# A change to a kernel

A Trainium2 kernel in raw Bass. Each change is traced through the code before it is run; then its result is given, and at the end why.

## The inputs

From the reference program:

~~~python
kernel_name = 'mk_pixart_seq_d2_seqx_r4_45ae61'
~~~

The reference program's inputs, by name, type and shape:

~~~text
x: float32 [64, 128, 256]
ctx_768: float32 [64, 128, 192]
cond_1024: float32 [64, 256]
L0_xcond_ln1_w: float32 [256]
L0_xcond_ln1_b: float32 [256]
L0_xcond_ln2_w: float32 [256]
L0_xcond_ln2_b: float32 [256]
L0_xcond_ln3_w: float32 [256]
L0_xcond_ln3_b: float32 [256]
L0_xcond_Wqkv: float32 [256, 768]
L0_xcond_bqkv: float32 [768]
L0_xcond_Wos: float32 [256, 256]
L0_xcond_bos: float32 [256]
L0_xcond_Wq: float32 [256, 256]
L0_xcond_bq: float32 [256]
L0_xcond_Wk: float32 [192, 256]
L0_xcond_bk: float32 [256]
L0_xcond_Wv: float32 [192, 256]
L0_xcond_bv: float32 [256]
L0_xcond_Woc: float32 [256, 256]
L0_xcond_boc: float32 [256]
L0_xcond_W1: float32 [256, 1024]
L0_xcond_b1: float32 [1024]
L0_xcond_W2: float32 [1024, 256]
L0_xcond_b2: float32 [256]
L0_xcond_Wmod: float32 [256, 1536]
L0_xcond_bmod: float32 [1536]
L1_xcond_ln1_w: float32 [256]
L1_xcond_ln1_b: float32 [256]
L1_xcond_g1_w: float32 [256, 256]
L1_xcond_g1_b: float32 [256]
L1_xcond_b1_w: float32 [256, 256]
L1_xcond_b1_b: float32 [256]
L1_xcond_ln2_w: float32 [256]
L1_xcond_ln2_b: float32 [256]
L1_xcond_g2_w: float32 [256, 256]
L1_xcond_g2_b: float32 [256]
L1_xcond_b2_w: float32 [256, 256]
L1_xcond_b2_b: float32 [256]
L1_xcond_sa_wq: float32 [256, 1024]
L1_xcond_sa_wkv: float32 [256, 2048]
L1_xcond_sa_wo: float32 [1024, 256]
L1_xcond_sa_bo: float32 [256]
L1_xcond_ca_lnc_w: float32 [192]
L1_xcond_ca_lnc_b: float32 [192]
L1_xcond_ca_wq: float32 [256, 1024]
L1_xcond_ca_wkv: float32 [192, 2048]
L1_xcond_ca_wo: float32 [1024, 256]
L1_xcond_ca_bo: float32 [256]
L1_xcond_ff_w1: float32 [256, 1024]
L1_xcond_ff_b1: float32 [1024]
L1_xcond_ff_w2: float32 [1024, 256]
L1_xcond_ff_b2: float32 [256]
~~~

## The kernel

This version passes the check below. Parts that the changes do not touch are left out, as marked.

~~~python
import concourse.bass as bass
from concourse import mybir
from concourse.alu_op_type import AluOpType as ALU
from collections import defaultdict, namedtuple
from contextlib import ExitStack
F = mybir.dt.float32
R = mybir.dt.float32r
ACT = mybir.ActivationFunctionType
AX = mybir.AxisListType.X
NB, T, D, CD = 64, 128, 256, 192
G = 4
NG = NB // G
NX = 4
NSTG = 3
NH = 3
NP0, NPT0 = 5, 6
NP1, NPT1 = 4, 4
CONTEXT = ("Wk", "Wv", "ck", "cv")
L0 = "L0_xcond_"
L1 = "L1_xcond_"
KIND = "aafbbf"
STEP = {"a": 16, "b": 16, "f": 8}
SET = (0, 1, 2, 3, 3, 4)
CROSS = (1, 4)
ATT = {0: 0, 1: 1, 3: 2, 4: 3}
FFN = {2: 0, 5: 1}
WFF = {2: ("W1", "W2", "b1"), 5: ("f1", "f2", "ff_b1")}
T0 = {0: 45}
END = {}
for _p in range(6):
    END[_p] = T0[_p] + STEP[KIND[_p]] * NG
    T0[_p + 1] = END[_p] + {1: 4, 2: 3, 4: 4}.get(_p, 0)
FIRST, LAST = T0[0] - 45, END[5] + 20
Tile = namedtuple("Tile", "n p a g b u")
# ... lines 35 to 38 left out
PLANS = (
# ... lines 40 to 45 left out
W = {}
# ... lines 47 to 51 left out
SOURCE = {k: L0 + k for k in ("Wqkv", "Wos", "Wq", "Wk", "Wv", "Woc", "W1", "W2")}
SOURCE.update(sq=L1 + "sa_wq", so=L1 + "sa_wo", cq=L1 + "ca_wq", co=L1 + "ca_wo", f1=L1 + "ff_w1", f2=L1 + "ff_w2")
PAIRED = {"sk": (L1 + "sa_wkv", 0), "sv": (L1 + "sa_wkv", 1024), "ck": (L1 + "ca_wkv", 0), "cv": (L1 + "ca_wkv", 1024)}
ROWS = {}
_n = 0
for _key, _r in [(L0 + k, 2) for k in ("ln1_w", "ln2_w", "ln3_w", "ln1_b", "ln2_b", "ln3_b")] + [
        (L1 + k, 2) for k in ("ln1_w", "ln2_w", "ln1_b", "ln2_b", "g1_b", "g2_b", "b1_b", "b2_b")] + [
        ("bqk", 4), ("bq", 2), ("bk", 2), ("b1", 8), ("ff_b1", 8), ("bmod", 12)]:
    ROWS[_key] = _n
    _n += _r
class Queue:
    def __init__(self, e):
        self.e, self.seen = e, {}
    def wait_ge(self, sem, value):
        if value > self.seen.get(sem.name, 0):
            self.seen[sem.name] = value
            self.e.wait_ge(sem, value)
class Banks:
    def __init__(self):
        self.at, self.back, self.turn = {}, {}, defaultdict(int)
    def add(self, use, banks, sem, value):
        bank = banks[self.turn[banks] % len(banks)]
        self.turn[banks] += 1
        self.at[use] = bank, self.back.get(bank, (sem, 0))
        self.back[bank] = (sem, value)
    def bank(self, use):
        return self.at[use][0]
    def free(self, use):
        return self.at[use][1]
class Ring:
    def __init__(self, size):
        self.size, self.at, self.back = size, {}, []
    def add(self, use, sem, value):
        self.at[use] = len(self.back)
        self.back.append((sem, value))
    def slot(self, use):
        return self.at[use] % self.size
    def free(self, use):
        k = self.at[use] - self.size
        return self.back[k] if k >= 0 else (self.back[0][0], 0)
def schedule():
    at = defaultdict(list)
    n = unit = 0
    for p, kind in enumerate(KIND):
        for g in range(NG):
            tg = T0[p] + STEP[kind] * g
            at["load_x", tg - {"a": 40, "b": 17, "f": 14}[kind]].append((p, g))
            norm = tg - {"a": 26, "b": 10, "f": 8}[kind]
# ... lines 100 to 130 left out
            if kind == "f":
                for j in range(8):
                    at["up", tg + j].append((p, g, j))
                    at["down", tg + j + 2].append((p, g, j))
                continue
            if kind == "a":
                for j in range(2):
# ... lines 138 to 143 left out
            if kind == "b":
                for j in range(8):
# ... lines 146 to 156 left out
                    unit += 1
                continue
            for b in range(G):
                tb = tg + 4 * b
# ... lines 161 to 171 left out
    e2, e3, e4 = END[2], END[3], END[4]
    chunks = [(T0[0] - 20, "Wqkv", 0), (T0[0] - 20, "Wqkv", 1)]
    for i, key in enumerate(("Wos", "Wq", "Wk", "Wv", "Woc")):
        chunks.append((T0[0] + 1 + 2 * i, key, 0))
    e1 = END[1]
    chunks += [(e1 - 17, "W1", 0), (e1 - 13, "W1", 1), (e1 - 2, "W2", 0), (e1 - 1, "W2", 1)]
    for i, (key, c) in enumerate((("sq", 0), ("sq", 1), ("sk", 0), ("sk", 1))):
# ... lines 179 to 183 left out
    for w, (tick, key, c) in enumerate(chunks):
# ... lines 185 to 188 left out
def build(nc, a, out):
    ctx = ExitStack()
    with ctx:
        def sb(name, shape, dt=F, stack=ctx):
            return stack.enter_context(nc.sbuf_tensor(name, shape, dt))
        def sem(name):
            return ctx.enter_context(nc.semaphore("s_" + name))
        STG = [sb(f"STG{i}", [128, 1024]) for i in range(NSTG)]
        WH = sb("WH", [128, 8192], R)
        WL = sb("WL", [128, 8192], R)
        X = [sb(f"X{i}", [128, G, D]) for i in range(NX)]
        Z = sb("Z", [128, G, D])
        HF = [sb(f"HF{i}", [128, 2, 512]) for i in range(2)]
        HH = [sb(f"HH{i}", [128, 2, 512], R) for i in range(NH)]
        HL = [sb(f"HL{i}", [128, 2, 512], R) for i in range(NH)]
        NM = [sb(f"NM{i}", [128, 8]) for i in range(2)]
        NM0 = [sb(f"NM0_{i}", [128, 8]) for i in range(3)]
        RL = [sb(f"RL{i}", [128, 4]) for i in range(NP0)]
        ST = [sb(f"ST{i}", [128, G, 6]) for i in range(2)]
        MV = [sb(f"MV{i}", [128, G, 2]) for i in range(2)]
        VE = [sb(f"VE{i}", [128, G]) for i in range(2)]
        RS = [sb(f"RS{i}", [128, G]) for i in range(2)]
        CST, CMV, CVE, CRS = (sb(k, s) for k, s in (("CST", [128, G, 6]), ("CMV", [128, G, 2]), ("CVE", [128, G]), ("CRS", [128, G])))
        MODS = sb("MODS", [128, 5, 2, NB])
        MODB = sb("MODB", [128, 5, 2, NB])
        ID = sb("ID", [128, 128])
        MASK = sb("MASK", [128, 2])
        ROPE = sb("ROPE", [128, 4, 128])
        COL = sb("COL", [128, 64])
        CCOL = sb("CCOL", [128, 4])
        MH = sb("MH", [128, G])
        TB = sb("TB", [128, 4, D])
        before, soft, gated, spare, first, second = (ExitStack() for _ in range(6))
        with before:
            PRO = sb("PRO", [128, 8192], stack=before)
        with soft:
            PR = [sb(f"PR{i}", [128, 512], stack=soft) for i in range(NP0)]
            PT = [sb(f"PT{i}", [128, 512], stack=soft) for i in range(NPT0)]
        with gated:
            GF = [sb(f"GF{i}", [128, 512], stack=gated) for i in range(3)]
            GL = [sb("GL0", [128, 512], R, stack=gated)]
            sb("HOLE0", [128, 512], stack=gated)
            GL += [sb(f"GL{i}", [128, 512], R, stack=gated) for i in (1, 2)]
            GH = [sb(f"GH{i}", [128, 512], R, stack=gated) for i in range(2)]
            sb("HOLE1", [128, 512], stack=gated)
            GH += [sb("GH2", [128, 512], R, stack=gated)]
        with spare:
            sb("PR_L1", [128, 512 * NP1], stack=spare)
            SW = [sb("SW0", [128, 512], stack=spare)]
# ... lines 238 to 240 left out
        CX = sb("CX", [128, G, 256])
        with first:
            OH = [sb(f"OH{i}", [128, 2, 128], R, stack=first) for i in range(3)]
            OL = [sb(f"OL{i}", [128, 2, 128], R, stack=first) for i in range(3)]
            AH = [sb(f"AH{i}", [128, 2, 512], R, stack=first) for i in range(2)]
            AL = [sb(f"AL{i}", [128, 2, 512], R, stack=first) for i in range(2)]
            V = [sb(f"V{i}", [128, 512], stack=first) for i in range(3)]
            ONES = sb("ONES", [128, 512], R, stack=first)
            BK = sb("BK", [128, 2, 256], R, stack=first)
        with second:
            QT = [sb(f"QT{i}", [128, 512], stack=second) for i in range(3)]
            KT = [sb(f"KT{i}", [128, 512], stack=second) for i in range(3)]
            SN = [sb(f"SN{i}", [128, 512], stack=second) for i in range(2)]
            OH1 = [sb(f"OH1{i}", [128, 4, 128], R, stack=second) for i in range(2)]
            OL1 = [sb(f"OL1{i}", [128, 4, 128], R, stack=second) for i in range(2)]
            ZR = sb("ZR", [128, 128], R, stack=second)
            V1 = [sb(f"V1{i}", [128, 512], stack=second) for i in range(8)]
        KBH, KBL = ([w[:, 4096 + 2048 * i:6144 + 2048 * i].rearrange("p (c e n) -> p c e n", c=2, e=2) for i in range(2)] for w in (WH, WL))
        BANKS = ctx.enter_context(nc.psum_tensor("BANKS", [128, 8, 512], F))
        PS = [BANKS[:, i, :] for i in range(8)]
        SCR = nc.dram_tensor("x_scratch", [NB, T, D], F, kind="Internal").ap()
        ROWB = PRO[0:64, 7424:7552]
        CROWB = PRO[0:4, 7552:7680]
        BKF = PRO[0:1, 7680:8192].rearrange("p (i n) -> p i n", i=2)
        CND = PRO[0:NB, 5120:5376]
        SIG = PRO[0:NB, 5376:5632]
        SIL = PRO[0:NB, 5632:5888]
        SLT = PRO[:, 5888:6016].rearrange("p (c b) -> p c b", c=2)
        CNT = PRO[:, 6016:6144].rearrange("p (c b) -> p c b", c=2)
        MOD = PRO[:, 6144:6144 + 20 * NB].rearrange("p (m b) -> p m b", m=20)
        s_ident, s_mask, s_rope, s_rows, s_crows, s_cond, s_wmod, s_wgb, s_bkin = (
            sem(k) for k in ("ident", "mask", "rope_in", "rows", "crows", "cond", "wmod", "wgb", "bkin"))
        s_tb = [sem(f"tb{p}") for p in range(6)]
        s_xin = [sem(f"xin{i}") for i in range(NX)]
        s_xout = [sem(f"xout{i}") for i in range(NX)]
        s_cin = sem("cin")
        s_win = [sem(f"win{i}") for i in range(NSTG)]
        s_pro_t, s_col, s_silu, s_sil, s_slt, s_mod_mm, s_mod, s_mods, s_half, s_vzero, s_bkz, s_bk = (
            sem(k) for k in ("pro_t", "col", "silu", "sil", "slt", "mod_mm", "mod", "mods", "half", "vzero", "bkz", "bk"))
        s_whi, s_wlo = sem("whi"), sem("wlo")
        s_st, s_mv, s_ve, s_rs, s_z = (sem(k) for k in ("st", "mv", "ve", "rs", "z"))
        s_cst, s_cmv, s_cve, s_crs, s_cz = (sem(k) for k in ("cst", "cmv", "cve", "crs", "cz"))
        s_turn, s_hf, s_hh, s_hl, s_hm = (sem(k) for k in ("turn", "hf", "hh", "hl", "hm"))
        s_bias, s_res = sem("bias"), sem("res")
        s_q, s_ah, s_al, s_k, s_kbh, s_kbl, s_v, s_vd = (sem(k) for k in ("q", "ah", "al", "k", "kbh", "kbl", "v", "vd"))
        s_s0, s_nm0, s_s, s_nm, s_exp, s_rl, s_nrm, s_t, s_pt_a, s_pt_d, s_pv0, s_pv = (
            sem(k) for k in ("s0", "nm0", "s", "nm", "exp", "rl", "nrm", "t", "pt_a", "pt_d", "pv0", "pv"))
        s_oh, s_ol, s_y = sem("oh"), sem("ol"), sem("y")
        s_qk, s_rt, s_zz, s_v1, s_va, s_zr = (sem(k) for k in ("qk", "rt", "zz", "v1", "va", "zr"))
        s_sw = [sem(f"sw{i}") for i in range(2)]
        s_up, s_gf, s_gh, s_gl, s_dn = (sem(k) for k in ("up", "gf", "gh", "gl", "dn"))
        at, chunks = schedule()
        ticks = range(FIRST, LAST)
        NL0 = 2 * 16 * NG
        def xq(p, g):
            return NG * p + g
        def cq(p, g):
            return (NG if p == 4 else 0) + g
        def npr(t):
            k = t.n % NL0
            return (k % NP1, k - NP1) if t.n >= NL0 else (k % NP0, k - NP0)
        def npt(t):
            k = t.n % NL0
            return (k % NPT1, k - NPT1) if t.n >= NL0 else (k % NPT0, k - NPT0)
        def pt_done(t):
            if t.n >= NL0:
                return s_pt_a, NL0 // 4 + t.n - NL0 + 1
            return (s_pt_a, t.n // 4 + 1) if t.u == 3 else (s_pt_d, 3 * (t.n // 4) + t.u + 1)
        def o_use(x):
            return NL0 // 4 + x.i
        def ffj(p, g, j):
            return 8 * (NG * FFN[p] + g) + j
        arrived, came = {}, [0] * NSTG
        for w, (_, key, c) in enumerate(chunks):
            came[w % NSTG] += 16 * {"Wk": 3, "Wv": 3, "ck": 1 + c, "cv": 1 + c}.get(key, 1)
            arrived[w] = came[w % NSTG]
        w_ready = {}
        for w, (_, key, c) in enumerate(chunks):
# ... lines 319 to 334 left out
        def v_use(p, g, m):
            return 8 * (NG * (ATT[p] - 2) + g) + m
        hid, hparts = Ring(NH), {}
        tp = Banks()
        UP, TWO, THREE, FOUR = (0, 1), (4, 5), (0, 1, 4), (4, 5, 6, 7)
        for tick in ticks:
# ... lines 341 to 349 left out
        for tick in ticks:
# ... lines 351 to 373 left out
            for stage in ("turn", "c_turn"):
                for x in at[stage, tick]:
                    hparts[stage, x] = len(hparts)
                    tp.add((stage, x), FOUR if x.p < 2 else THREE if KIND[x.p] == "b" else TWO, s_hf, len(hparts))
            for x in at["out", tick]:
                if x.j == 0:
# ... lines 380 to 382 left out
                tp.add(("up", p, g, j), UP, s_gf, ffj(p, g, j) + 1)
            for p, g, j in at["down", tick]:
                if j == 0:
                    for b in range(G):
                        tp.add(("down", p, g, b), ((2, 3, 6, 7)[b],), s_res, 4 * xq(p, g) + b + 1)
        def h_of(p, g, context=False):
            return hid.at[context, p, g], hid.slot((context, p, g))
        def wview(buf, key):
            off, rows, c, n = W[key]
            return buf[0:rows, off:off + c * n].rearrange("p (c n) -> p c n", c=c)
        def col(name, j=0):
            return COL[:, ROWS[name] + j:ROWS[name] + j + 1]
        def wchunk(key, c):
            off, rows, cc, n = W[key]
            size = 768 if key == "Wqkv" else 1024
            return rows, size * c, min(size, cc * n - size * c), off + size * c
        block = ctx.enter_context(nc.Block())
        @block.sync
        def _(e):
            q = Queue(e)
            e.dma_start(ID[:, :], a["c_ident"]).then_inc(s_ident, 16)
            for key, r in ROWS.items():
                src = {"bqk": a[L0 + "bqkv"][0:512], "bq": a[L0 + "bq"], "bk": a[L0 + "bk"], "b1": a[L0 + "b1"],
                       "ff_b1": a[L1 + "ff_b1"], "bmod": a[L0 + "bmod"]}
                v = src[key] if key in src else a[key]
                n = {"bqk": 4, "b1": 8, "ff_b1": 8, "bmod": 12}.get(key, 2)
                e.dma_start(ROWB[r:r + n, :], v.rearrange("(r c) -> r c", c=128)).then_inc(s_rows, 16)
            for r, key in ((0, L1 + "ca_lnc_w"), (2, L1 + "ca_lnc_b")):
                e.dma_start(CROWB[r:r + 1, :], a[key][0:128].unsqueeze(0)).then_inc(s_crows, 16)
                for i in range(2):
                    e.dma_start(CROWB[r + 1:r + 2, 64 * i:64 * i + 64], a[key][128:CD].unsqueeze(0)).then_inc(s_crows, 16)
            e.dma_start(CND, a["cond_1024"]).then_inc(s_cond, 16)
            e.dma_start(PRO[:, 0:3072].rearrange("p (c n) -> p c n", c=2),
                        a[L0 + "Wmod"].rearrange("(c p) n -> p c n", p=128)).then_inc(s_wmod, 16)
            def biases(p):
                names = {0: (L0 + "bos", None), 1: (L0 + "boc", L0 + "bv"), 2: (L0 + "b2",), 3: (L1 + "sa_bo",), 4: (L1 + "ca_bo",),
                         5: (L1 + "ff_b2",)}[p]
                for i, key in enumerate(names):
                    v = a[L0 + "bqkv"][512:768] if key is None else a[key]
                    if p > 1:
                        q.wait_ge(s_bias, 64 * (p - 1))
                    e.dma_start(TB[:, 2 * (p % 2) + i, :], v.partition_broadcast(128)).then_inc(s_tb[p], 16)
            for tick in ticks:
                for p, g in at["load_x", tick]:
                    u = xq(p, g)
                    src = a["x"] if p == 0 else SCR
                    q.wait_ge(s_xout[u % NX], 16 * (u // NX))
                    e.dma_start(X[u % NX][:, :, :], src[G * g:G * g + G].rearrange("b t d -> t b d")).then_inc(s_xin[u % NX], 16)
                if tick == FIRST + 7:
                    for i, k in enumerate(("g1_w", "g2_w", "b1_w", "b2_w")):
                        e.dma_start(PRO[:, 3072 + 512 * i:3584 + 512 * i].rearrange("p (c n) -> p c n", c=2),
                                    a[L1 + k].rearrange("(c p) n -> p c n", p=128)).then_inc(s_wgb, 16)
                    e.dma_start(MASK[:, :], a["c_mask"]).then_inc(s_mask, 16)
                    e.dma_start(BKF[:, 0, :], a[L0 + "bqkv"][256:512].unsqueeze(0)).then_inc(s_bkin, 16)
                    e.dma_start(BKF[:, 1, :], a[L0 + "bk"].unsqueeze(0)).then_inc(s_bkin, 16)
                    e.dma_start(ROPE[:, :, :], a["c_rope"]).then_inc(s_rope, 16)
                for p in range(6):
                    if tick == T0[p] - 17:
                        biases(p)
                for w, key, c in at["w_load", tick]:
                    rows, lo, m, _ = wchunk(key, c)
                    off, _, cc, n = W[key]
                    q.wait_ge(s_wlo, w - NSTG + 1)
                    stage, ready = STG[w % NSTG], s_win[w % NSTG]
                    if key in ("sk", "sv"):
                        name, k0 = PAIRED[key]
                        e.dma_start(stage[:, 0:m], a[name][128 * c:128 * c + 128, k0:k0 + m]).then_inc(ready, 16)
                    elif key in ("ck", "cv"):
# ... lines 451 to 453 left out
                        else:
                            e.dma_start(stage[0:64, 0:m], a[name][128:CD, k0:k0 + m]).then_inc(ready, 16)
                            e.dma_start(stage[64:128, 0:m], a[name][128:CD, k0:k0 + m]).then_inc(ready, 16)
                    elif key in CONTEXT:
                        e.dma_start(stage[:, 0:n], a[SOURCE[key]][0:128, :]).then_inc(ready, 16)
                        e.dma_start(stage[0:64, n:2 * n], a[SOURCE[key]][128:CD, :]).then_inc(ready, 16)
                        e.dma_start(stage[64:128, n:2 * n], a[SOURCE[key]][128:CD, :]).then_inc(ready, 16)
                    elif n >= 768:
                        c0, k0 = divmod(lo, n)
                        src = a[SOURCE[key]].rearrange("(c p) n -> p c n", p=rows)[:, c0, k0:k0 + m]
                        e.dma_start(stage[0:rows, 0:m], src).then_inc(ready, 16)
                    else:
                        c0, c1 = lo // n, (lo + m) // n
                        src = a[SOURCE[key]].rearrange("(c p) n -> p c n", p=rows)[:, c0:c1, :]
                        e.dma_start(stage[0:rows, 0:m].rearrange("p (c n) -> p c n", n=n), src).then_inc(ready, 16)
                for p, g in at["load_c", tick]:
                    u = cq(p, g)
                    if u:
                        pp, gg = (4, g - 1) if p == 4 and g else (1, (u - 1) % NG)
                        q.wait_ge(s_turn, hparts["c_turn", Part(pp, gg, 1, 0)] + 1)
                    src = a["ctx_768"][G * g:G * g + G].rearrange("b t d -> t b d")
                    e.dma_start(CX[:, :, 0:CD], src).then_inc(s_cin, 16)
                    e.dma_start(CX[:, :, CD:256], src[:, :, 128:CD]).then_inc(s_cin, 16)
                for w, stage in enumerate(("q1", "k1")):
                    for x in at[stage, tick]:
# ... lines 479 to 494 left out
        def _(e):
            q = Queue(e)
            def three(o, pieces, first=True, last=True):
                n = len(pieces)
                for i, (lh, ll, rh, rl) in enumerate(pieces):
                    e.matmul(o, lh, rh, start=first and i == 0, stop=False)
                    e.matmul(o, lh, rl, start=False, stop=False)
                    made = e.matmul(o, ll, rh, start=False, stop=last and i == n - 1)
                return made
            def project_t(key, col0, h, bank, first=True):
                wh, wl = wview(WH, key), wview(WL, key)
                s = slice(col0, col0 + 128)
                if key not in CONTEXT:
                    return three(bank[:, :], [(wh[:, c, s], wl[:, c, s], HH[h][:, c, :], HL[h][:, c, :]) for c in range(2)], first)
                three(bank[:, :], [(wh[:, 0, s], wl[:, 0, s], HH[h][:, 0, :], HL[h][:, 0, :])], first, False)
                e.matmul(bank[:, :], wh[:, 1, s], HH[h][:, 1, :], start=False, stop=False)
                return e.matmul(bank[:, :], wl[:, 1, s], HH[h][:, 1, :], start=False, stop=True)
            def project(key, col0, width, h, b, bank):
                wh, wl = wview(WH, key), wview(WL, key)
                s, cols = slice(128 * b, 128 * b + 128), slice(col0, col0 + width)
                o = bank[:, 0:width]
                if key not in CONTEXT:
                    return three(o, [(HH[h][:, c, s], HL[h][:, c, s], wh[:, c, cols], wl[:, c, cols]) for c in range(2)])
                three(o, [(HH[h][:, 0, s], HL[h][:, 0, s], wh[:, 0, cols], wl[:, 0, cols])], True, False)
                e.matmul(o, HH[h][:, 1, s], wh[:, 1, cols], start=False, stop=False)
                return e.matmul(o, HH[h][:, 1, s], wl[:, 1, cols], start=False, stop=True)
            def modulation(sets, done):
                for s in sets:
                    for m in (range(4 * s, 4 * s + 4) if s < 3 else [12 + 2 * (s - 3) + i for i in (0, 1, 4, 5)]):
                        if m < 12:
                            ls = [PRO[:, 1536 * c + 128 * m:1536 * c + 128 * m + 128] for c in range(2)]
                            rhs = SLT
                            q.wait_ge(s_wmod, 16)
                        else:
                            k, j = divmod(m - 12, 2)
                            ls = [PRO[:, 3072 + 512 * k + 256 * c + 128 * j:3072 + 512 * k + 256 * c + 128 * j + 128] for c in range(2)]
                            rhs = CNT
                            q.wait_ge(s_wgb, 64)
                        bank = PS[done % 4]
                        q.wait_ge(s_mod, done - 3)
                        e.matmul(bank[:, 0:NB], ls[0], rhs[:, 0, :], start=True, stop=False)
                        e.matmul(bank[:, 0:NB], ls[1], rhs[:, 1, :], start=False, stop=True).then_inc(s_mod_mm, 1)
                        done += 1
            q.wait_ge(s_ident, 16)
            q.wait_ge(s_rows, 16 * len(ROWS))
            q.wait_ge(s_crows, 96)
            e.transpose(PS[4][:, 0:64], ROWB, ID[0:64, 0:64])
            e.transpose(PS[4][:, 64:68], CROWB, ID[0:4, 0:4]).then_inc(s_pro_t, 1)
            q.wait_ge(s_sil, 1)
            for c in range(2):
                e.transpose(PS[5][:, 64 * c:64 * c + 64], SIL[:, 128 * c:128 * c + 128], ID[0:64, 0:64])
                made = e.transpose(PS[5][:, 128 + 64 * c:192 + 64 * c], CND[:, 128 * c:128 * c + 128], ID[0:64, 0:64])
            made.then_inc(s_pro_t, 1)
            q.wait_ge(s_slt, 1)
            modulation([0], 0)
            for tick in ticks:
                if tick == T0[0] - 6:
                    modulation([1, 2, 3, 4], 4)
                for x in at["scores0", tick]:
                    ga = xq(x.p, x.g)
                    s = slice(128 * x.b, 128 * x.b + 128)
                    q.wait_ge(s_mod, 20)
                    q.wait_ge(s_al, 2 * ga + 2)
                    q.wait_ge(s_kbl, 2 * ga + 2)
                    q.wait_ge(s_exp, 4 * (4 * ga + x.b) + 2 * x.h - 2)
                    for c in range(2):
                        for k, (qt, kt) in enumerate(((AH, KBH), (AH, KBL), (AL, KBH))):
                            for r in (2 * x.h, 2 * x.h + 1):
                                rows = slice(32 * r, 32 * r + 32)
                                made = e.matmul(PS[r][:, 256 * c:256 * c + 256].rearrange("p (e n) -> p e n", e=2), qt[ga % 2][rows, c, s],
                                                kt[ga % 2][rows, c, :, s], start=k == 0, stop=k == 2)
                    made.then_inc(s_s0, 1)
                for p, g, j in at["q", tick]:
# ... lines 568 to 626 left out
                for x in at["scores", tick]:
# ... lines 628 to 630 left out
                    for b in range(G):
                        s = slice(128 * b, 128 * b + 128)
                        for e_ in range(2):
                            rows = slice(64 * e_, 64 * e_ + 64)
                            made = e.matmul(PS[2 + e_][:, s], QT[x.i % 3][rows, s], KT[x.i % 3][rows, s], start=True, stop=True)
                    made.then_inc(s_s, 1)
                for p, g, m in at["v1", tick]:
# ... lines 638 to 653 left out
                    u, h = h_of(x.p, x.g, x.p == 4)
                    key = "ck" if x.p == 4 else "sk"
                    q.wait_ge(s_hl, 2 * u + 2)
                    if x.p == 4:
                        q.wait_ge(s_hm, cq(x.p, x.g) + 1)
                    q.wait_ge(s_wlo, w_ready[key])
                    q.wait_ge(*tp.free(("k1", x.i)))
                    project_t(key, 128 * x.j, h, PS[tp.bank(("k1", x.i))]).then_inc(s_qk, 1)
                for t in at["p_turn", tick]:
                    bank = PS[tp.bank(("p", t.n))]
                    q.wait_ge(s_nrm, t.n + 1)
                    q.wait_ge(*tp.free(("p", t.n)))
                    for h in range(4):
                        made = e.transpose(bank[:, 128 * h:128 * h + 128], PR[npr(t)[0]][:, 128 * h:128 * h + 128], ID[:, :])
                    made.then_inc(s_t, 1)
                for x in at["turn", tick]:
                    bank = PS[tp.bank(("turn", x))]
                    q.wait_ge(s_z, xq(x.p, x.g) + 1)
                    q.wait_ge(*tp.free(("turn", x)))
                    for b in (range(2 * x.i, 2 * x.i + 2) if KIND[x.p] == "a" else range(G)):
                        made = e.transpose(bank[:, 128 * b:128 * b + 128], Z[:, b, 128 * x.c:128 * x.c + 128], ID[:, :])
                    made.then_inc(s_turn, 1)
                for x in at["c_turn", tick]:
                    bank = PS[tp.bank(("c_turn", x))]
                    u = cq(x.p, x.g)
                    q.wait_ge(s_cin, 32 * (u + 1))
                    if x.p == 4:
                        q.wait_ge(s_cz, x.g + 1)
                    q.wait_ge(*tp.free(("c_turn", x)))
                    for b in range(G):
                        made = e.transpose(bank[:, 128 * b:128 * b + 128], CX[:, b, 128 * x.c:128 * x.c + 128], ID[:, :])
                    made.then_inc(s_turn, 1)
                for x in at["out", tick]:
                    key, k = ("co" if x.p == 4 else "so"), x.i % 2
                    wh, wl = wview(WH, key), wview(WL, key)
                    q.wait_ge(s_ol, o_use(x) + 1)
                    if x.j == 0:
                        q.wait_ge(s_zr, 1)
                        for i in range(2):
                            q.wait_ge(*tp.free(("y", x.p, x.g, i)))
                            e.matmul(PS[6 + i][:, :].rearrange("p (r t) -> p r t", r=4), ZR[:, :], ZR[:, :].unsqueeze(1).broadcast_to([128, 4, 128]),
                                     start=True, stop=False)
                    q.wait_ge(s_wlo, w_ready[key])
# ... lines 697 to 707 left out
                for p, g, j in at["down", tick]:
                    f = ffj(p, g, j)
                    wh, wl = wview(WH, WFF[p][1]), wview(WL, WFF[p][1])
                    gh, gl = GH[f % 3], GL[f % 3]
                    q.wait_ge(s_gl, f + 1)
                    q.wait_ge(s_wlo, w_ready[WFF[p][1]])
                    if j == 0:
                        q.wait_ge(s_exp, NL0)
                        for b in range(G):
                            q.wait_ge(*tp.free(("down", p, g, b)))
                    for b in range(G):
                        s = slice(128 * b, 128 * b + 128)
                        made = three(PS[(2, 3, 6, 7)[b]][:, 0:D], [(gh[:, s], gl[:, s], wh[:, j, :], wl[:, j, :])], j == 0, j == 7)
                    made.then_inc(s_dn, 1)
        @block.scalar
        def _(e):
            q = Queue(e)
            q.wait_ge(s_cond, 16)
            e.activation(SIG, CND, ACT.Exp, scale=-1.0).then_inc(s_silu, 1)
            for tick in ticks:
                for p, g, j in at["q_high", tick]:
                    ga = xq(p, g)
                    q.wait_ge(s_q, 2 * ga + j + 1)
                    q.wait_ge(s_col, 1)
                    q.wait_ge(s_s0, 8 * ga - 8)
                    e.activation(AH[ga % 2][:, j, :], PS[tp.bank(("q", p, g, j))][:, :], ACT.Identity, bias=col("bq" if p else "bqk", j)).then_inc(s_ah, 1)
                for p, g, j in at["k_high", tick]:
                    ga = xq(p, g)
                    q.wait_ge(s_k, 2 * ga + j + 1)
                    q.wait_ge(s_mask, 16)
                    q.wait_ge(s_s0, 8 * ga - 8)
                    bank = PS[tp.bank(("k", p, g, j))]
                    e.activation(KBH[ga % 2][:, j, 0, :], bank[:, :], ACT.Copy, scale=MASK[:, 0:1])
                    e.activation(KBH[ga % 2][:, j, 1, :], bank[:, :], ACT.Copy, scale=MASK[:, 1:2]).then_inc(s_kbh, 1)
                for x in at["high0", tick]:
                    vi = 4 * xq(x.p, x.g) + x.b
                    q.wait_ge(s_pv0, vi + 1)
# ... lines 745 to 795 left out
                for x in at["c_hf", tick]:
# ... lines 797 to 800 left out
                    if x.p == 4:
                        e.activation(o, i, ACT.Identity, bias=CCOL[:, 2 + x.c:3 + x.c], scale=CCOL[:, x.c:x.c + 1]).then_inc(s_hf, 1)
                    else:
                        e.activation(o, i, ACT.Copy).then_inc(s_hf, 1)
# ... lines 805 to 810 left out
                for w, key, c in at["w_split", tick]:
                    rows, _, m, o = wchunk(key, c)
                    q.wait_ge(s_win[w % NSTG], arrived[w])
                    if (key, c) in w_free:
                        q.wait_ge(*w_free[key, c])
                    e.activation(WH[0:rows, o:o + m], STG[w % NSTG][0:rows, 0:m], ACT.Copy).then_inc(s_whi, 1)
        @block.vector
        def _(e):
            q = Queue(e)
            def modulation(sets, done):
                for s in sets:
                    for m in (range(4 * s, 4 * s + 4) if s < 3 else [12 + 2 * (s - 3) + i for i in (0, 1, 4, 5)]):
                        if m < 12:
                            bias = col("bmod", m)
                        else:
                            k, j = divmod(m - 12, 2)
                            bias = col(L1 + ("g1_b", "g2_b", "b1_b", "b2_b")[k], j)
                        q.wait_ge(s_mod_mm, done + 1)
                        e.tensor_scalar(MOD[:, m, :], PS[done % 4][:, 0:NB], bias, None, ALU.add, ALU.bypass).then_inc(s_mod, 1)
                        done += 1
                    q.wait_ge(s_mod, done)
                    for c in range(2):
                        if s < 3:
                            shift, scale = MOD[:, 4 * s + c, :], MOD[:, 4 * s + 2 + c, :]
                            w, b = col(f"{L0}ln{s + 1}_w", c), col(f"{L0}ln{s + 1}_b", c)
                        else:
                            scale, shift = MOD[:, 12 + 2 * (s - 3) + c, :], MOD[:, 16 + 2 * (s - 3) + c, :]
                            w, b = col(f"{L1}ln{s - 2}_w", c), col(f"{L1}ln{s - 2}_b", c)
                        e.tensor_scalar(MODS[:, s, c, :], scale, 1.0, w, ALU.add, ALU.mult)
                        e.tensor_scalar(MODB[:, s, c, :], scale, 1.0, b, ALU.add, ALU.mult).then_inc(s_slt, 1)
                        q.wait_ge(s_slt, 2 + 2 * s + c)
                        made = e.tensor_tensor(MODB[:, s, c, :], MODB[:, s, c, :], shift, ALU.add)
                    made.then_inc(s_mods, 1)
            q.wait_ge(s_silu, 1)
            e.tensor_scalar(SIG, SIG, 1.0, None, ALU.add, ALU.bypass).then_inc(s_silu, 1)
            q.wait_ge(s_silu, 2)
            e.reciprocal(SIG, SIG).then_inc(s_silu, 1)
            q.wait_ge(s_silu, 3)
            q.wait_ge(s_cond, 16)
            e.tensor_tensor(SIL, CND, SIG, ALU.mult).then_inc(s_sil, 1)
            q.wait_ge(s_pro_t, 1)
            e.tensor_copy(COL[:, :], PS[4][:, 0:64])
            e.tensor_copy(CCOL[:, :], PS[4][:, 64:68]).then_inc(s_col, 1)
            q.wait_ge(s_col, 1)
            q.wait_ge(s_pro_t, 2)
            e.tensor_copy(CNT, PS[5][:, 128:256].rearrange("p (c b) -> p c b", c=2))
            e.tensor_copy(SLT, PS[5][:, 0:128].rearrange("p (c b) -> p c b", c=2)).then_inc(s_slt, 1)
            modulation([0], 0)
            for tick in ticks:
                if tick == T0[0] - 6:
                    modulation([1, 2, 3, 4], 4)
                if tick == T0[0] - 14:
                    q.wait_ge(s_bkin, 32)
                    q.wait_ge(s_bkz, 2)
                    e.tensor_copy(BK[0:1, :, :], BKF).then_inc(s_bk, 1)
                    q.wait_ge(s_bk, 1)
                    e.tensor_tensor(BK[32:33, :, :], BKF, BK[0:1, :, :].bitcast(F), ALU.subtract).then_inc(s_bk, 1)
                for x in at["max0", tick]:
                    q.wait_ge(s_s0, x.i + 1)
                    q.wait_ge(s_exp, 2 * x.i - 4)
                    e.tensor_reduce(NM0[x.i % 3][:, :], BANKS[:, 2 * x.h:2 * x.h + 2, :].rearrange("p r (h k) -> p (r h) k", h=4), AX, ALU.max,
                                    negate=True).then_inc(s_nm0, 1)
                for t in at["p_copy", tick]:
                    if t.n < NL0 and t.u != 3:
                        q.wait_ge(s_t, t.n + 1)
                        q.wait_ge(s_pv0, npt(t)[1] // 4 + 1)
                        e.tensor_copy(PT[npt(t)[0]][:, :], PS[tp.bank(("p", t.n))][:, :]).then_inc(s_pt_d, 1)
# ... lines 878 to 903 left out
                for p, g, j in at["q_low", tick]:
                    ga = xq(p, g)
                    q.wait_ge(s_ah, 2 * ga + j + 1)
                    e.scalar_tensor_tensor(AL[ga % 2][:, j, :], PS[tp.bank(("q", p, g, j))][:, :], col("bq" if p else "bqk", j), AH[ga % 2][:, j, :].bitcast(F),
                                           ALU.add, ALU.subtract).then_inc(s_al, 1)
                for p, g, j in at["k_low", tick]:
# ... lines 910 to 926 left out
                for w, stage in enumerate(("q1", "k1")):
                    for x in at[stage, tick]:
                        r = 2 * x.i + w
                        src = PS[tp.bank((stage, x.i))][:, :].rearrange("p (b t) -> p b t", b=G)
                        cs, sn = (ROPE[:, 2 * w + i, :].unsqueeze(1).broadcast_to([128, G, 128]) for i in range(2))
                        q.wait_ge(s_qk, r + 1)
                        q.wait_ge(s_s, x.i - 2)
                        q.wait_ge(s_rope, 16)
                        e.tensor_tensor((QT, KT)[w][x.i % 3][:, :].rearrange("p (b t) -> p b t", b=G), src, cs, ALU.mult)
                        if r >= 2:
                            q.wait_ge(s_sw[r % 2], 32 * (r // 2))
                        e.tensor_tensor(SN[r % 2][:, :].rearrange("p (b t) -> p b t", b=G), src, sn, ALU.mult).then_inc(s_rt, 1)
                for x in at["low", tick]:
                    q.wait_ge(s_oh, o_use(x) + 1)
# ... lines 941 to 950 left out
                for x in at["stats", tick]:
                    u = xq(x.p, x.g)
                    q.wait_ge(s_xin[u % NX], 16 * (u // NX + 1))
                    e.bn_stats(ST[u % 2][:, x.b, :], X[u % NX][:, x.b, :]).then_inc(s_st, 1)
                    q.wait_ge(s_st, 4 * u + x.b + 1)
# ... lines 956 to 975 left out
                for x in at["c_stats", tick]:
                    u = cq(x.p, x.g)
                    q.wait_ge(s_cin, 32 * (u + 1))
                    e.bn_stats(CST[:, x.b, :], CX[:, x.b, 0:CD]).then_inc(s_cst, 1)
                    q.wait_ge(s_cst, 4 * x.g + x.b + 1)
                    e.bn_aggr(CMV[:, x.b, :], CST[:, x.b, :]).then_inc(s_cmv, 1)
# ... lines 982 to 1010 left out
                for w, key, c in at["w_split", tick]:
                    rows, _, m, o = wchunk(key, c)
                    q.wait_ge(s_whi, w + 1)
                    e.tensor_tensor(WL[0:rows, o:o + m], STG[w % NSTG][0:rows, 0:m], WH[0:rows, o:o + m].bitcast(F), ALU.subtract).then_inc(s_wlo, 1)
        @block.gpsimd
        def _(e):
            q = Queue(e)
            e.memset(MH[:, :], -0.5).then_inc(s_half, 1)
            for v in V:
                e.memset(v[:, :], 0.0).then_inc(s_vzero, 1)
            e.memset(BK[:, :, :].bitcast(F), 0.0).then_inc(s_bkz, 1)
            e.memset(ONES[:, :].bitcast(F), 1.0).then_inc(s_bkz, 1)
            for tick in ticks:
                if tick == T0[3] - 14:
                    q.wait_ge(s_y, NL0 // 4)
                    e.memset(ZR[:, :].bitcast(F), 0.0).then_inc(s_zr, 1)
                for t in at["normal", tick]:
                    p3 = PR[npr(t)[0]][:, :].rearrange("p (h k) -> p h k", h=4)
                    q.wait_ge(s_rl, t.n + 1)
                    e.tensor_tensor(p3, p3, RL[npr(t)[0]][:, :].unsqueeze(2).broadcast_to([128, 4, 128]), ALU.mult).then_inc(s_nrm, 1)
                for x in at["split", tick]:
                    u, k = h_of(x.p, x.g)
                    q.wait_ge(s_hh, 2 * u + x.c + 1)
                    e.tensor_tensor(HL[k][:, x.c, :], HF[u % 2][:, x.c, :], HH[k][:, x.c, :].bitcast(F), ALU.subtract).then_inc(s_hl, 1)
                for x in at["c_split", tick]:
                    u, k = h_of(x.p, x.g, True)
                    q.wait_ge(s_hh, 2 * u + x.c + 1)
                    e.tensor_tensor(HL[k][:, x.c, :], HF[u % 2][:, x.c, :], HH[k][:, x.c, :].bitcast(F), ALU.subtract).then_inc(s_hl, 1)
                for w, stage in enumerate(("q1_add", "k1_add")):
                    for x in at[stage, tick]:
                        r, z = 2 * x.i + w, (QT, KT)[w][x.i % 3]
                        q.wait_ge(s_rt, r + 1)
                        q.wait_ge(s_sw[r % 2], 32 * (r // 2 + 1))
                        e.tensor_tensor(z[:, :], z[:, :], SW[r % 2][:, :], ALU.add).then_inc(s_zz, 1)
                for p, g, j in at["up", tick]:
                    f = ffj(p, g, j)
                    q.wait_ge(s_gh, f + 1)
                    q.wait_ge(*((s_pv0, NL0 // 4) if p == 2 else (s_pv, 16 * NG)))
                    e.tensor_tensor(GL[f % 3][:, :], GF[f % 3][:, :], GH[f % 3][:, :].bitcast(F), ALU.subtract).then_inc(s_gl, 1)
                for p, g in at["root", tick]:
                    u = xq(p, g)
                    q.wait_ge(s_half, 1)
                    q.wait_ge(s_ve, u + 1)
                    e.tensor_tensor(RS[u % 2][:, :], VE[u % 2][:, :], MH[:, :], ALU.pow).then_inc(s_rs, 1)
                for p, g in at["c_root", tick]:
                    q.wait_ge(s_cve, g + 1)
                    e.tensor_tensor(CRS[:, :], CVE[:, :], MH[:, :], ALU.pow).then_inc(s_crs, 1)
                for x in at["bias", tick]:
                    u = xq(x.p, x.g)
                    xb = X[u % NX][:, x.b, :]
                    q.wait_ge(s_z, u + 1)
                    q.wait_ge(s_tb[x.p], 32 if x.p < 2 else 16)
                    e.tensor_tensor(xb, xb, TB[:, 2 * (x.p % 2), :], ALU.add).then_inc(s_bias, 1)
_INS = ["x", "ctx_768", "cond_1024"] + [L0 + k for k in (
    "ln1_w", "ln1_b", "ln2_w", "ln2_b", "ln3_w", "ln3_b", "Wqkv", "bqkv", "Wos", "bos", "Wq", "bq", "Wk", "bk", "Wv", "bv",
    "Woc", "boc", "W1", "b1", "W2", "b2", "Wmod", "bmod")] + [L1 + k for k in (
        "ln1_w", "ln1_b", "g1_w", "g1_b", "b1_w", "b1_b", "ln2_w", "ln2_b", "g2_w", "g2_b", "b2_w", "b2_b", "sa_wq", "sa_wkv",
        "sa_wo", "sa_bo", "ca_lnc_w", "ca_lnc_b", "ca_wq", "ca_wkv", "ca_wo", "ca_bo", "ff_w1", "ff_b1", "ff_w2", "ff_b2")]
def _constants():
    import numpy as np
    f = np.float32
    inv = (f(1.0) / np.power(f(10000.0), np.arange(0, 64, 2, dtype=f) / f(64))).astype(f)
    ang = (np.arange(128, dtype=f)[:, None] * inv[None, :]).astype(f).astype(np.float64)
    s, c = np.sin(ang), np.cos(ang)
    cs = np.repeat(c.T, 2, axis=0)
    sn = np.stack([s.T, -s.T], axis=1).reshape(64, 128)
    rope = np.tile(np.stack([cs / 8, sn / 8, cs, sn], axis=1), (2, 1, 1)).astype(f)
    mask = (0.25 * (np.arange(128)[:, None] // 16 % 2 == np.arange(2)[None, :])).astype(f)
    return {"c_ident": np.eye(128, dtype=f), "c_mask": mask, "c_rope": rope}
def kernel(**inputs):
    import numpy as np
# ... lines 1082 to 1085 left out
    for name, arr in [(n, inputs[n]) for n in _INS] + list(_constants().items()):
        arr = np.ascontiguousarray(arr)
        arrays["in_" + name] = arr
        aps[name] = nc.dram_tensor("in_" + name, arr.shape, mybir.dt.from_np(arr.dtype), kind="ExternalInput").ap()
    out = nc.dram_tensor("out_0", (NB, T, D), F, kind="ExternalOutput").ap()
# ... lines 1091 to 1094 left out
~~~

## The check

Each version is built for the chip and then run in the instruction-level simulator with its race detector on. The run must end, and the outputs must be finite and agree with the reference within bounds. A version can fail by a data race, a semaphore race, a deadlock, NaN or inf, wrong values, a read of memory that it has not written, or a refusal by the build. The simulator fills memory that was never written with NaN and refuses most reads of bytes that still belong to an earlier tile.

## Change 1, to the kernel above

~~~diff
--- before.py
+++ after.py
@@ -397,23 +397,22 @@
             size = 768 if key == "Wqkv" else 1024
             return rows, size * c, min(size, cc * n - size * c), off + size * c
         block = ctx.enter_context(nc.Block())
+        def row(e, key, r):
+            src = {"bqk": a[L0 + "bqkv"][0:512], "bq": a[L0 + "bq"], "bk": a[L0 + "bk"], "b1": a[L0 + "b1"],
+                   "ff_b1": a[L1 + "ff_b1"], "bmod": a[L0 + "bmod"]}
+            v = src[key] if key in src else a[key]
+            n = {"bqk": 4, "b1": 8, "ff_b1": 8, "bmod": 12}.get(key, 2)
+            e.dma_start(ROWB[r:r + n, :], v.rearrange("(r c) -> r c", c=128)).then_inc(s_rows, 16)
         @block.sync
         def _(e):
             q = Queue(e)
+            wmod = a[L0 + "Wmod"].rearrange("(c p) n -> p c n", p=128)
+            e.dma_start(CND, a["cond_1024"]).then_inc(s_cond, 16)
             e.dma_start(ID[:, :], a["c_ident"]).then_inc(s_ident, 16)
-            for key, r in ROWS.items():
-                src = {"bqk": a[L0 + "bqkv"][0:512], "bq": a[L0 + "bq"], "bk": a[L0 + "bk"], "b1": a[L0 + "b1"],
-                       "ff_b1": a[L1 + "ff_b1"], "bmod": a[L0 + "bmod"]}
-                v = src[key] if key in src else a[key]
-                n = {"bqk": 4, "b1": 8, "ff_b1": 8, "bmod": 12}.get(key, 2)
-                e.dma_start(ROWB[r:r + n, :], v.rearrange("(r c) -> r c", c=128)).then_inc(s_rows, 16)
-            for r, key in ((0, L1 + "ca_lnc_w"), (2, L1 + "ca_lnc_b")):
-                e.dma_start(CROWB[r:r + 1, :], a[key][0:128].unsqueeze(0)).then_inc(s_crows, 16)
-                for i in range(2):
-                    e.dma_start(CROWB[r + 1:r + 2, 64 * i:64 * i + 64], a[key][128:CD].unsqueeze(0)).then_inc(s_crows, 16)
-            e.dma_start(CND, a["cond_1024"]).then_inc(s_cond, 16)
-            e.dma_start(PRO[:, 0:3072].rearrange("p (c n) -> p c n", c=2),
-                        a[L0 + "Wmod"].rearrange("(c p) n -> p c n", p=128)).then_inc(s_wmod, 16)
+            e.dma_start(PRO[:, 0:3072].rearrange("p (c n) -> p c n", c=2)[:, :, 0:512], wmod[:, :, 0:512]).then_inc(s_wmod, 16)
+            e.dma_start(X[0][:, :, :], a["x"][0:G].rearrange("b t d -> t b d")).then_inc(s_xin[0], 16)
+            for key, r in list(ROWS.items())[14:]:
+                row(e, key, r)
             def biases(p):
                 names = {0: (L0 + "bos", None), 1: (L0 + "boc", L0 + "bv"), 2: (L0 + "b2",), 3: (L1 + "sa_bo",), 4: (L1 + "ca_bo",),
                          5: (L1 + "ff_b2",)}[p]
@@ -425,10 +424,13 @@
             for tick in ticks:
                 for p, g in at["load_x", tick]:
                     u = xq(p, g)
+                    if u == 0:
+                        continue
                     src = a["x"] if p == 0 else SCR
                     q.wait_ge(s_xout[u % NX], 16 * (u // NX))
                     e.dma_start(X[u % NX][:, :, :], src[G * g:G * g + G].rearrange("b t d -> t b d")).then_inc(s_xin[u % NX], 16)
                 if tick == FIRST + 7:
+                    e.dma_start(PRO[:, 0:3072].rearrange("p (c n) -> p c n", c=2)[:, :, 512:1536], wmod[:, :, 512:1536]).then_inc(s_wmod, 16)
                     for i, k in enumerate(("g1_w", "g2_w", "b1_w", "b2_w")):
                         e.dma_start(PRO[:, 3072 + 512 * i:3584 + 512 * i].rearrange("p (c n) -> p c n", c=2),
                                     a[L1 + k].rearrange("(c p) n -> p c n", p=128)).then_inc(s_wgb, 16)
@@ -524,7 +526,7 @@
                         if m < 12:
                             ls = [PRO[:, 1536 * c + 128 * m:1536 * c + 128 * m + 128] for c in range(2)]
                             rhs = SLT
-                            q.wait_ge(s_wmod, 16)
+                            q.wait_ge(s_wmod, 16 if s == 0 else 32)
                         else:
                             k, j = divmod(m - 12, 2)
                             ls = [PRO[:, 3072 + 512 * k + 256 * c + 128 * j:3072 + 512 * k + 256 * c + 128 * j + 128] for c in range(2)]
@@ -536,15 +538,15 @@
                         e.matmul(bank[:, 0:NB], ls[1], rhs[:, 1, :], start=False, stop=True).then_inc(s_mod_mm, 1)
                         done += 1
             q.wait_ge(s_ident, 16)
-            q.wait_ge(s_rows, 16 * len(ROWS))
-            q.wait_ge(s_crows, 96)
-            e.transpose(PS[4][:, 0:64], ROWB, ID[0:64, 0:64])
-            e.transpose(PS[4][:, 64:68], CROWB, ID[0:4, 0:4]).then_inc(s_pro_t, 1)
             q.wait_ge(s_sil, 1)
             for c in range(2):
                 e.transpose(PS[5][:, 64 * c:64 * c + 64], SIL[:, 128 * c:128 * c + 128], ID[0:64, 0:64])
                 made = e.transpose(PS[5][:, 128 + 64 * c:192 + 64 * c], CND[:, 128 * c:128 * c + 128], ID[0:64, 0:64])
             made.then_inc(s_pro_t, 1)
+            q.wait_ge(s_rows, 16 * len(ROWS))
+            q.wait_ge(s_crows, 96)
+            e.transpose(PS[4][:, 0:64], ROWB, ID[0:64, 0:64])
+            e.transpose(PS[4][:, 64:68], CROWB, ID[0:4, 0:4]).then_inc(s_pro_t, 1)
             q.wait_ge(s_slt, 1)
             modulation([0], 0)
             for tick in ticks:
@@ -722,8 +724,14 @@
         @block.scalar
         def _(e):
             q = Queue(e)
+            for key, r in list(ROWS.items())[:14]:
+                row(e, key, r)
             q.wait_ge(s_cond, 16)
             e.activation(SIG, CND, ACT.Exp, scale=-1.0).then_inc(s_silu, 1)
+            for r, key in ((0, L1 + "ca_lnc_w"), (2, L1 + "ca_lnc_b")):
+                e.dma_start(CROWB[r:r + 1, :], a[key][0:128].unsqueeze(0)).then_inc(s_crows, 16)
+                for i in range(2):
+                    e.dma_start(CROWB[r + 1:r + 2, 64 * i:64 * i + 64], a[key][128:CD].unsqueeze(0)).then_inc(s_crows, 16)
             for tick in ticks:
                 for p, g, j in at["q_high", tick]:
                     ga = xq(p, g)
@@ -849,14 +857,15 @@
             q.wait_ge(s_cond, 16)
             e.tensor_tensor(SIL, CND, SIG, ALU.mult).then_inc(s_sil, 1)
             q.wait_ge(s_pro_t, 1)
-            e.tensor_copy(COL[:, :], PS[4][:, 0:64])
-            e.tensor_copy(CCOL[:, :], PS[4][:, 64:68]).then_inc(s_col, 1)
-            q.wait_ge(s_col, 1)
-            q.wait_ge(s_pro_t, 2)
             e.tensor_copy(CNT, PS[5][:, 128:256].rearrange("p (c b) -> p c b", c=2))
             e.tensor_copy(SLT, PS[5][:, 0:128].rearrange("p (c b) -> p c b", c=2)).then_inc(s_slt, 1)
-            modulation([0], 0)
             for tick in ticks:
+                if tick == T0[0] - 25:
+                    q.wait_ge(s_pro_t, 2)
+                    e.tensor_copy(COL[:, :], PS[4][:, 0:64])
+                    e.tensor_copy(CCOL[:, :], PS[4][:, 64:68]).then_inc(s_col, 1)
+                    q.wait_ge(s_col, 1)
+                    modulation([0], 0)
                 if tick == T0[0] - 6:
                     modulation([1, 2, 3, 4], 4)
                 if tick == T0[0] - 14:
~~~

### Trace

1. Hunks in order.
 (a) Sync prologue: `row(e, key, r)` becomes a helper. CND loads first, then ID. Wmod is cut to columns 0:512 on `s_wmod`. X[0] loads early on `s_xin[0]`. `ROWS` items 14 onward stay here.
 (b) `load_x` skips u == 0. At `FIRST + 7` a second Wmod DMA, columns 512:1536, also increments `s_wmod` by 16.
 (c) PE `modulation`: the wait becomes `16 if s == 0 else 32`.
 (d) PE prologue: the PS[5] transposes of SIL and CND come before the PS[4] transposes of ROWB and CROWB, so `s_pro_t` 1 and 2 swap meaning.
 (e) Scalar issues the first 14 `ROWS` DMAs and the six CROWB DMAs.
 (f) Vector copies CNT and SLT at `s_pro_t` 1. COL, CCOL and `modulation([0], 0)` move to tick `T0[0] - 25` = 20.

2. Rows. `ROWS` has 6 + 8 + 6 = 20 keys. `[:14]` covers both ln lists and `[14:]` covers bqk, bq, bk, b1, ff_b1 and bmod. All 20 are loaded once, into disjoint rows of ROWB. The increments now come from two queues, but PE waits `16 * len(ROWS)` = 320, which is the sum of all of them. Only the complete set meets it. CROWB has 2 × 3 = 6 DMAs, 96 in all, and the wait is 96. Both close on the full totals.

3. X[0]. The early DMA gives `s_xin[0]` 16, and stats waits `16 * (u // NX + 1)` = 16 for u = 0. The next load into slot 0 is u = 4, which waits `s_xout[0]` at 16, hence after group 0 is stored. With u == 0 skipped there is no double load. Closed by `q.wait_ge(s_xout[u % NX], 16 * (u // NX))`.

4. Wmod contents. For s = 0, m = 0..3, so the slices are 1536c + 128m through 1536c + 511, inside columns 0:512 of each c. For s = 1 and 2, m runs 4..11, columns 512 to 1535, which the second DMA loads. The bytes match the halves, if each wait really means its half.

5. Does `s_wmod >= 16` mean that the first half has landed? The first DMA is issued in the prologue: `[:, :, 0:512]).then_inc(s_wmod, 16)`. The second is issued at tick `FIRST + 7` = 7 on the same sync queue. What might hold the second until PE has passed its wait? `FIRST` = 45 - 45 = 0. The printed sync sites before that point are `load_x`, first at tick 45 - 40 = 5 and skipped for u = 0 (g = 1 comes at tick 21); `biases(0)` at tick 28; and `w_load`, whose wait `w - NSTG + 1` is at most 0 for w = 0..2. The X[0] load and six row DMAs lie between, none with a wait. Attention stages such as `q1` belong to far later ticks. So sync issues both halves back to back, with no semaphore between them.

6. Can increments of the second then count toward 16? The Trainium skill's DMA page says that completion is not FIFO per issuing engine, that each participating engine posts its own +1, and that two DMAs in flight sharing one semaphore can pass a wait before the earlier one has fully landed; it calls for one semaphore per in-flight slot. Here each DMA is spread over 16 engines. A fast engine can post its +1 for both halves, so 16 can be reached while a slow engine still owes its share of columns 0:512. PE then runs `e.matmul(bank[:, 0:NB], ls[0], ...)` on weights not yet written. The wait at 16 can be met by either DMA's increments. Before the change there was one DMA on `s_wmod`, so the mixture was impossible.

7. Could other PE waits cover it? Before the matmul PE waits `s_ident`, `s_sil`, `s_rows` 320, `s_crows` 96 and `s_slt` 1. The row DMAs come after the first half on sync, but their completion does not imply its landing, and none of these orders sync's issue of the second half behind PE. The gap stays open. The 32 wait for s = 1 and 2 is the full total and is sound.

8. PSUM bank 4. PE's prologue formerly waited on an `s_slt` that came after the COL copies; now `s_slt` 1 precedes them. The `turn` transposes for phase 0 use FOUR = (4, 5, 6, 7), whose first `tp.free` value is 0, so PS[4] could be overwritten before COL is copied. PE waits `s_z` first, though, and Z and its statistics are placed relative to norm = 45 - 26 = 19. The tick of the Z write is left out; a tick after 20 on a chain through vector would order it behind the copies. This is not settled by printed lines.

9. Order on vector and deadlock. `s_slt` reaches 1 from the SLT copy, and `modulation` waits 2 onward, as before. PE's `modulation([0])` waits `done - 3` ≤ 0 on `s_mod`, so it does not need vector to have reached tick 20. `s_pro_t` 2 depends on DMAs, earlier PE work and `s_sil` 1, which vector raises before it waits for `s_pro_t` 2 at tick 20. No cycle shows. `q_high` still waits `s_col`. CND is read by scalar after `s_cond`, and by the PE transposes through `s_sil`, which follows vector's own `s_cond` wait.

10. Legality. The moved DMAs run on the sync and scalar queues, DRAM to SBUF, with no cast; the transposes and copies only move. Nothing here suggests a refusal.

11. Weighing. The shared `s_wmod` with a wait at half its total, both DMAs in flight and nothing between them, is present on every schedule as an ambiguous wait. The PS[4] hazard rests on unseen ticks and ranks second. A detector that orders one queue's increments would let the first fault through, which leaves some chance of a pass. The forecast is a semaphore race on `s_wmod` at the first modulation.

Verdict before the run: it fails with a semaphore race (chance of passing: 22 in 100).

### Result

The version failed with a semaphore race.

~~~text
SemaphoreRace: PE (I-2686) waits for semaphore $106 s_wmod >= 16, which can be met by SP (I-54) (incremented it to 16) and also by SP (I-65) (incremented it to 32): on hardware the wait may pass after either.
~~~

## Trying a fix

Steps 5 and 6 found this fault. PE (I-2686) waits for `s_wmod >= 16`; SP (I-54) is the load of columns 0:512 and SP (I-65) that of 512:1536, which raises the total to 32. The second load needs its own semaphore, so that each 16 belongs to one DMA.

~~~diff
--- before.py
+++ after.py
@@ -271,4 +271,5 @@
         s_ident, s_mask, s_rope, s_rows, s_crows, s_cond, s_wmod, s_wgb, s_bkin = (
             sem(k) for k in ("ident", "mask", "rope_in", "rows", "crows", "cond", "wmod", "wgb", "bkin"))
+        s_wmod2 = sem("wmod2")
         s_tb = [sem(f"tb{p}") for p in range(6)]
         s_xin = [sem(f"xin{i}") for i in range(NX)]
@@ -431,5 +432,5 @@
                     e.dma_start(X[u % NX][:, :, :], src[G * g:G * g + G].rearrange("b t d -> t b d")).then_inc(s_xin[u % NX], 16)
                 if tick == FIRST + 7:
-                    e.dma_start(PRO[:, 0:3072].rearrange("p (c n) -> p c n", c=2)[:, :, 512:1536], wmod[:, :, 512:1536]).then_inc(s_wmod, 16)
+                    e.dma_start(PRO[:, 0:3072].rearrange("p (c n) -> p c n", c=2)[:, :, 512:1536], wmod[:, :, 512:1536]).then_inc(s_wmod2, 16)
                     for i, k in enumerate(("g1_w", "g2_w", "b1_w", "b2_w")):
                         e.dma_start(PRO[:, 3072 + 512 * i:3584 + 512 * i].rearrange("p (c n) -> p c n", c=2),
@@ -527,5 +528,5 @@
                             ls = [PRO[:, 1536 * c + 128 * m:1536 * c + 128 * m + 128] for c in range(2)]
                             rhs = SLT
-                            q.wait_ge(s_wmod, 16 if s == 0 else 32)
+                            q.wait_ge(s_wmod if s == 0 else s_wmod2, 16)
                         else:
                             k, j = divmod(m - 12, 2)
~~~

Each weight semaphore now has one DMA and a wait for its full 16, so neither load can stand in for the other. Set 0 reads only columns 0:512, and sets 1 and 2 only 512:1536. One more semaphore should fit. The remaining risk is `PS[4]`: the first `turn` must follow the `COL` copies at tick 20, which likely holds because `s_z` comes later, but the Z line is left out. Chance of passing: 86 in 100.

The patched version failed with a data race.

~~~text
PsumBankConflict: PSUM bank conflict (core 0): PE WRITE(BANKS) and the earlier DVE READ(BANKS) both use PSUM bank 4, partitions 0-31, and nothing orders them: the earlier instruction is DVE instruction #20 and engine PE is only synchronized with DVE instructions through #18. Two engines may not access one 2048-byte PSUM bank within the same 32-partition quadrant at the same time, reads included and whether or not their bytes overlap (here partitions 0-127 on DVE and 0-127 on PE): the bank is one single-ported RAM per partition and the hardware does not arbitrate. On trn2 the NEFF runs to completion and NRT reports TRAINIUM_NC_ERROR_TYPE_PSUM_COLLISION (NRT_EXEC_COMPLETED_WITH_ERR, code 1004), a colliding read can return corrupted data and a colliding Activation or DVE write is mostly dropped; measured for every pairing of a PE write, an Activation read or write and a DVE read or write in one block, clean across quadrants and across banks. Order the two with a semaphore wait, or put them on different banks. (neuron-cc's scheduler fences such pairs, in a pass concourse does not run; Ti
~~~

### A second try, on top of the first

The semaphore race on `s_wmod` is gone, and the `PS[4]` hazard of step 8, which it hid, now shows. The message, cut at its end, sets a PE write to bank 4 against an earlier read by DVE instruction #20, while PE is ordered only behind #18. The printed DVE reads of bank 4 that early are the copies to `COL` and `CCOL`. Change 1 moved both behind the `SLT` copy, to tick 20, so `s_slt` 1 no longer covers them. The PE write is likely the first `turn`, whose `s_z` wait is then met by vector work placed before tick 20, contrary to the first forecast. `tp.free` gives 0 for a first use, and `tp` knows nothing of the prologue. The repair must order `turn` behind both copies: `s_col` 1, raised by the second, does so. A wait in the PE prologue ahead of `modulation([0], 0)` would hold PE longer than needed.

~~~diff
--- before.py
+++ after.py
@@ -672,4 +672,5 @@
                 for x in at["turn", tick]:
                     bank = PS[tp.bank(("turn", x))]
+                    q.wait_ge(s_col, 1)
                     q.wait_ge(s_z, xq(x.p, x.g) + 1)
                     q.wait_ge(*tp.free(("turn", x)))
~~~

`s_col` has one increment, on the second copy, and DVE runs in order, so PE writes bank 4 only after both reads. The copies need `s_pro_t` 2, which PE raises in its prologue, so no cycle is visible. `Queue` emits the wait once. `PS[5]` stays covered by `s_slt` 1, and banks 0 to 3 by `s_mod`. A left-out vector stage before tick 20 that needs a `turn` would deadlock, which is unlikely. Chance of passing: 88 in 100.

The patched version passed the check.

The run confirms that the two repairs together pass; it was not run on a chip. They cure both faults. The `turn` wait adds only the order that bank 4 needs, and holds PE, with the work queued behind the first `turn`, only until the `COL` and `CCOL` copies are done; the split load stays. That the `turn` write is the one in the message, and that no vector stage before tick 20 needs it, rested on left-out lines; the pass fits both.

## Why change 1 failed

Two rules decide the case. The first comes from the message and the Trainium skill's DMA page: a wait for one DMA of two in flight needs a semaphore that the other does not increment, or has to ask for the total of both. Before the change a single DMA incremented `s_wmod`, so the wait at 16 was its full total.

A chip is exposed too: PE could multiply weights of columns 0:512 not yet written.

The second comes from the second message, and the skill's PSUM page states it as well: two engines' accesses to one bank and quadrant need an order between them, reads included. Before the change the copies to `COL` and `CCOL` came ahead of the `SLT` copy on the in-order vector engine, so PE's `q.wait_ge(s_slt, 1)` covered them. After the move neither that wait nor the later one on `s_z` did. On a chip a colliding read can return wrong data, here biases and norm weights.

The trace in hindsight. The forecast was right. Steps 5 and 6 decided it: both halves leave sync with no semaphore between them, and the wait at 16 is half the total.

Step 8 named the second fault and left it open, since it rests on left-out ticks. The run after the first try settled it: the conflict on bank 4 was real, and the order hoped for through a Z written after tick 20 was not there. Ranking it second was sound only for which message would come first. The patched version closes it with the `s_col` wait.

To carry over. When one load is split into two DMAs, check whether any wait asks for less than the total on a semaphore that both increment; unless the second is issued only after that wait has passed, or after the first DMA's full count has arrived, each half needs its own semaphore. When a copy out of PSUM is moved later, find the wait that used to cover it, and check that the next access of that bank by another engine is still ordered behind the copy; if no other wait does so, add one on the copy itself.
